# A change to a kernel

A Trainium2 kernel in raw Bass. Each change is traced through the code before it is run; then its result is given, and at the end why.

## The inputs

From the reference program:

~~~python
kernel_name = 'mk_xattn_ffn_d2_seqx_r8_2a8dde'
~~~

The reference program's inputs, by name, type and shape:

~~~text
x: float32 [2, 512, 128]
ctx_1024: float32 [2, 154, 128]
mask_BxS2_bk0: bool [2, 154]
L0_xattn_Wq: float32 [128, 128]
L0_xattn_bq: float32 [128]
L0_xattn_Wk: float32 [128, 128]
L0_xattn_bk: float32 [128]
L0_xattn_Wv: float32 [128, 128]
L0_xattn_bv: float32 [128]
L0_xattn_Wo: float32 [128, 128]
L0_xattn_bo: float32 [128]
L0_xattn_gamma: float32 [128]
L0_xattn_beta: float32 [128]
L0_ffn_wf: float32 [128, 128]
L0_ffn_uf: float32 [128, 128]
L0_ffn_bf: float32 [128]
L0_ffn_wi: float32 [128, 128]
L0_ffn_ui: float32 [128, 128]
L0_ffn_bi: float32 [128]
L0_ffn_wc: float32 [128, 128]
L0_ffn_uc: float32 [128, 128]
L0_ffn_bc: float32 [128]
L0_ffn_wo: float32 [128, 128]
L0_ffn_uo: float32 [128, 128]
L0_ffn_bo: float32 [128]
L0_ffn_in_c: float32 [128]
L1_xattn_Wq: float32 [128, 128]
L1_xattn_bq: float32 [128]
L1_xattn_Wkv: float32 [128, 256]
L1_xattn_bkv: float32 [256]
L1_xattn_Wo: float32 [128, 128]
L1_xattn_bo: float32 [128]
L1_ffn_Wg: float32 [128, 8]
L1_ffn_bg: float32 [8]
L1_ffn_W1: float32 [8, 128, 256]
L1_ffn_b1: float32 [8, 256]
L1_ffn_W2: float32 [8, 256, 128]
L1_ffn_b2: float32 [8, 128]
~~~

## The kernel

This version passes the check below. Parts that the changes do not touch are left out, as marked.

~~~python
from contextlib import ExitStack
import concourse.bass as bass
from concourse import mybir
P = 128
NB = 2
NJ = 4
T = NJ * P
TK = 154
KB = 32
TKP = P + KB
KR = TK - P
H = 16
HD = P // H
# ... lines 14 to 20 stand in the diff
BP = 64
EPS_LN = 1e-5
EPS_DEN = 1e-6
MASKED = -3e38
QK_SCALE = float(HD) ** -0.5
SLOTS = ((0, 0), (0, 1), (1, 0), (1, 1), (0, 2), (2, 0))
ROW_MASK = len(SLOTS) * HD
ROW_MAX = ROW_MASK + 1
ROWS_SCORE = ROW_MASK + 1
# ... lines 30 to 37 left out
AX = mybir.AxisListType
# ... lines 39 to 43 left out
R_BK0, R_BV0, R_BV1 = R_BG + E, R_BG + E + P, R_BG + E + 2 * P
N_ROWS = R_BV1 + P
# ... lines 46 to 57 stand in the diff
            return ctx.enter_context(nc.sbuf_tensor(name, shape, dt))
        bank = [ctx.enter_context(nc.psum_tensor(f"bank{i}", [P, 512], F32)) for i in range(8)]
        def sem(name):
            return ctx.enter_context(nc.semaphore(name))
# ... lines 62 to 64 left out
        mask_u = sb("mask_u", [1, NB, TKP], U8)
        mask_b = sb("mask_b", [1, NB, TKP], BF16)
# ... lines 67 to 71 left out
        row = sb("row", [P, N_ROWS])
# ... lines 73 to 81 left out
        pick_e = sb("pick_e", [3 * E, E, P], BF16)
        ident = sb("ident", [P, P])
# ... lines 84 to 92 left out
        gate1 = sb("gate1", [P, 3])
# ... lines 94 to 99 stand in the diff
        rstd = sb("rstd", [P, N_LN, NB, NJ])
        neg_mean = sb("neg_mean", [P, N_LN, NB, NJ])
        mean_rstd = sb("mean_rstd", [P, N_LN, NB, NJ])
        k0 = sb("k0", [P, NB, 2, P])
        k0_b = sb("k0_b", [P, NB, 2, P])
        k0_m = sb("k0_m", [P, NB, 2, P])
        k0_e = sb("k0_e", [P, NB, 2, P])
# ... lines 107 to 111 left out
        a_f = sb("a_f", [P, NB, T])
        q_m = sb("q_m", [P, NB, T])
        q_e = sb("q_e", [P, NB, T])
# ... lines 115 to 117 left out
        r_t = sb("r_t", [P, NB, NJ, P])
# ... lines 119 to 121 left out
        g_act = sb("g_act", [P, NB, 3, T])
# ... lines 123 to 125 left out
        cell = y_t[:].rearrange("p b j d -> p b (j d)")
# ... lines 127 to 130 left out
        s_n = a_n
# ... lines 132 to 154 stand in the diff
        e_n = z_n
        e_f = z_f
        e_h = sb("e_h", [P, NB, T], F32R)
# ... lines 158 to 169 left out
        hit2w = sb("hit2w", [P, NB, NJ, E])
# ... lines 171 to 183 stand in the diff
        ld_ctx = sem("ld_ctx")
        ld_row = sem("ld_row")
        ld_col = sem("ld_col")
        ld_mask = sem("ld_mask")
# ... lines 188 to 206 left out
        mask_ready = sem("mask_ready")
# ... lines 208 to 223 left out
        k_stacked = [sem(f"k_stacked{b}") for b in range(NB)]
# ... lines 225 to 256 left out
        q_stacked = [sem(f"q_stacked{b}") for b in range(NB)]
        score_mm = sem("score_mm")
        max_taken = sem("max_taken")
        nm_parts = sem("nm_parts")
        nm_tr = sem("nm_tr")
        nm_f_ready = sem("nm_f_ready")
# ... lines 263 to 270 stand in the diff
        o_f_ready = sem("o_f_ready")
# ... lines 272 to 285 left out
        comb_tr = sem("comb_tr")
        comb_f_ready = sem("comb_f_ready")
        comb_b_mm = sem("comb_b_mm")
        comb_b_ready = sem("comb_b_ready")
# ... lines 290 to 295 left out
        y_mm = sem("y_mm")
        y_f_ready = sem("y_f_ready")
        y_tr = sem("y_tr")
        res_ready = sem("res_ready")
# ... lines 300 to 316 stand in the diff
            for b in range(NB):
                sp.dma_start(x_t[:, b], x[b].rearrange("(p j) d -> p j d", j=NJ)).then_inc(ld_x[b], 16)
            sp.dma_start(row[:], rows.partition_broadcast(P)).then_inc(ld_row, 16)
# ... lines 320 to 325 left out
            sp.wait_ge(mask_ready, 1)
# ... lines 327 to 357 left out
        def _(pool):
            steps = [0]
            def link(ins):
                steps[0] += 1
                ins.then_inc(pool_step, 1)
                pool.wait_ge(pool_step, steps[0])
# ... lines 364 to 370 left out
            def rstd_of(n, b):
                k = n * NB + b
                pool.wait_ge(var_ready, k + 1)
                link(pool.tensor_tensor(rstd[:, n, b], vare[:, n, b], m_half[:], ALU.pow))
                pool.tensor_tensor(mean_rstd[:, n, b], neg_mean[:, n, b], rstd[:, n, b], ALU.mult)\
                    .then_inc(rstd_ready, 1)
            def weight_lo(k):
                pool.wait_ge(w_hi, k + 1)
                w, h, lo = (w1_s, w1_h, w1_l) if k < 4 else (w2_s, w2_h, w2_l)
# ... lines 380 to 394 left out
            pool.tensor_tensor(k_part[:, :, 2], k_r1[:], k_part[:, :, 1], ALU.subtract).then_inc(k_parts, 1)
            for b in range(NB):
                rstd_of(LN_R, b)
            for b in range(NB):
                rstd_of(LN_X1, b)
# ... lines 400 to 417 stand in the diff
            pool.wait_ge(w_lo, 4)
# ... lines 419 to 432 left out
            pool.tensor_tensor(b2_part[:, 2], b2_r[:], b2_part[:, 1], ALU.subtract).then_inc(b2_ready, 1)
            for k in range(4, 8):
                weight_lo(k)
            def hidden_lo(b, e):
                for c in range(HC):
# ... lines 438 to 441 left out
                    if g >= NH:
# ... lines 443 to 449 stand in the diff
                hidden_lo(0, e)
# ... lines 451 to 453 left out
        def _(act):
            act.dma_start(ctx_t[:, :, 0:TK], ctxt).then_inc(ld_ctx, 16)
            act.dma_start(wc_s[:], w_ctx).then_inc(ld_ctx, 16)
            act.dma_start(col[:], cols).then_inc(ld_col, 16)
            act.dma_start(mask_u[:, :, 0:TK], mask).then_inc(ld_mask, 16)
            def copy_out(src, dst, ready, n, done):
                act.wait_ge(ready, n)
                nc.scalar.activation(dst, src, ACT.Copy).then_inc(done, 1)
# ... lines 462 to 512 left out
            nc.scalar.activation(uo_half[:], wf_s[:, 7 * P:8 * P], ACT.Copy, scale=0.5).then_inc(uo_ready, 1)
# ... lines 514 to 516 left out
            for b in range(NB):
# ... lines 518 to 523 stand in the diff
                    if step == 0 and g == 2:
                        copy_out(bank[7][:], z_f[:, 1], z_tr, 2, z_f_ready)
# ... lines 526 to 537 left out
            def max_out(b, k):
# ... lines 539 to 558 stand in the diff
                    nc.scalar.activation(e_f[:, b], first, ACT.Copy).then_inc(e_f_ready, 1)
                elif piece == T_GATE:
# ... lines 561 to 574 stand in the diff
                    g = n * HC + c
                    act.wait_ge(h1_mm, g + 1)
                    if g >= NH:
                        act.wait_ge(y_mm, (g - NH) // HC + 1)
                        n_pool, n_dve = lo_counts(g - NH + 1)
                        act.wait_ge(hid_lo_pool, n_pool)
                        if n_dve:
                            act.wait_ge(hid_lo_dve, n_dve)
                    v = e * HC + c
                    nc.scalar.activation(hid[:, g % NH], bank[RING[g % 4]][:], ACT.Relu,
                                         bias=col[:, C_B1 + v:C_B1 + v + 1], scale=1.0).then_inc(hid_full, 1)
            def hidden_hi(n):
# ... lines 587 to 615 stand in the diff
                for j in range(NJ):
                    last = pe.transpose(dst[:, j * P:(j + 1) * P], src[:, j], ident[:])
# ... lines 618 to 640 left out
            def numerator(b):
# ... lines 642 to 647 left out
                for j in range(NJ):
                    o = bank[4 + b][:, j * P:(j + 1) * P]
                    pe.matmul(o, a_f[:, b, j * P:(j + 1) * P], ident[:], start=j == 0, stop=False,
                              skip_group_check=True)
# ... lines 652 to 697 left out
            for b in range(NB):
                pe.matmul(bank[b][:], uo_half[:], cell[:, 1], start=False, stop=True).then_inc(h_mm, 1)
# ... lines 700 to 706 left out
            for b in range(NB):
                pe.wait_ge(s_ready, b + 1)
                pe.wait_ge(s_ready_act, b + 1)
# ... lines 710 to 746 stand in the diff
                if i < HG:
                    last = pe.matmul(o[:], k_stack[BP * b:BP * b + ROWS_ALL, hq * HG + i, 0:P],
                                     q_stack[BP * b:BP * b + ROWS_ALL, hq * HG + i], start=True, stop=True)
                else:
                    for g in range(HG):
# ... lines 752 to 787 stand in the diff
                    pe.wait_ge(o_f_ready, b + 1)
                    for j in range(NJ):
                        last = pe.matmul(second[:, j * P:(j + 1) * P], o_f[:, b, j * P:(j + 1) * P],
                                         w3_s[:, P:2 * P], start=True, stop=True)
                    last.then_inc(att1_mm, 1)
                elif piece == T_IN:
                    pe.wait_ge(e_ready, b + 1)
                    transposes(first, e_n[:, b], e_tr)
                elif piece == T_GATE:
                    pe.wait_ge(e_f_ready, b + 1)
                    for j in range(NJ):
                        last = pe.matmul(second[:, j * E:(j + 1) * E], e_f[:, b, j * P:(j + 1) * P],
                                         w3_s[:, 2 * P:2 * P + E], start=True, stop=True)
                    last.then_inc(logit_mm, 1)
                elif piece == T_COMB:
                    pe.wait_ge(comb_ready, b + 1)
                    pe.wait_ge(e_l_ready, b + 1)
                    comb_ps = first[0:3 * E, 0:T // 2].bitcast(BF16)
                    for j in range(NJ):
                        last = pe.transpose(comb_ps[:, j * P:(j + 1) * P], comb_part[:, b, j], ident_b[:])
                    last.then_inc(comb_tr, 1)
            def comb_spread(n):
                b, e = divmod(n, E)
                if e == 0:
# ... lines 812 to 818 stand in the diff
                if e == 0:
                    pe.wait_ge(e_l_ready, b + 1)
# ... lines 821 to 827 stand in the diff
                    wh, wl = w1_h[:, e, c * P:(c + 1) * P], w1_l[:, e, c * P:(c + 1) * P]
                    pe.matmul(o, wh, e_h[:, b], start=True, stop=False)
                    pe.matmul(o, wh, e_l[:, b], start=False, stop=False)
# ... lines 831 to 837 stand in the diff
                        pe.matmul(y, b2_part[:, k], comb_f[:, b], start=k == 0, stop=False)
                for c in range(HC):
                    g = n * HC + c
                    pe.wait_ge(hid_hi[c], n + 1)
                    n_pool, n_dve = lo_counts(g + 1)
                    pe.wait_ge(hid_lo_pool, n_pool)
                    if n_dve:
                        pe.wait_ge(hid_lo_dve, n_dve)
# ... lines 846 to 849 left out
                last.then_inc(y_mm, 1)
# ... lines 851 to 893 stand in the diff
                    comb_spread(n + 1)
# ... lines 895 to 898 left out
        def _(dve):
            steps = [0]
            def link(ins):
                steps[0] += 1
                ins.then_inc(dve_step, 1)
                dve.wait_ge(dve_step, steps[0])
            def ln_stats(n, b, src):
# ... lines 906 to 912 left out
                dve.tensor_scalar(vare[:, n, b], mv[:, n, b, :, 1], EPS_LN, None, ALU.add).then_inc(var_ready, 1)
# ... lines 914 to 920 left out
            def by_tile(ap):
                return ap.rearrange("p (j d) -> p j d", j=NJ)
            dve.memset(ctx_t[:, :, TK:TKP], 0.0).then_inc(pad_ready, 1)
            dve.memset(eps_den[:], EPS_DEN).then_inc(eps_ready, 1)
# ... lines 925 to 931 stand in the diff
            for g in range(HG):
                last = dve.tensor_copy(ctx_rep[:, :, g], ctx_t[:, :, P:TKP])
# ... lines 934 to 936 left out
# ... lines 937 to 949 stand in the diff
                dve.tensor_tensor(k0_b[:, b, 0], bank[b][:, 0:P], row[:, R_BK0:R_BK0 + P], ALU.add)
# ... lines 951 to 954 left out
                dve.tensor_tensor(v0[:, b, 1, 0:P], bank[2 + b][:, P:2 * P], row[:, R_BV0:R_BV0 + P],
                                  ALU.add).then_inc(v0_ready, 1)
            def keys_phi(b):
                dve.wait_ge(k0_exp, b + 1)
                dve.scalar_tensor_tensor(out=k0[:, b], in0=k0_b[:, b], scalar=1.0, in1=k0_e[:, b],
                                         op0=ALU.add, op1=ALU.max).then_inc(k0_ready, 1)
# ... lines 961 to 967 left out
            def reciprocal(b):
                dve.wait_ge(den_ready, b + 1)
                dve.reciprocal(rden[:, b], den[:, b]).then_inc(rden_ready, 1)
# ... lines 971 to 994 left out
            dve.tensor_scalar(c0_half[:], col[:, C_INC:C_INC + 1], 0.5, None, ALU.mult).then_inc(gate_c_ready, 1)
# ... lines 996 to 1004 stand in the diff
                                                scalar=mv[:, LN_R, 0, j, 0:1], in1=gamma[:, j],
                                                op0=ALU.subtract, op1=ALU.mult)
# ... lines 1007 to 1035 left out
            for b in range(NB):
                dve.wait_ge(h_tr, b + 1)
                dve.tensor_tensor(x2[:, b], by_tile(bank[6 + b][:]), x1[:, b], ALU.add).then_inc(x2_ready, 1)
# ... lines 1039 to 1042 left out
            for b in range(NB):
# ... lines 1044 to 1046 left out
                dve.tensor_copy(q_part[:, b, 0], q1[:, b]).then_inc(q_parts, 1)
                dve.wait_ge(q_parts, 3 * b + 1)
                link(dve.tensor_tensor(q_r1[:, b], q1[:, b], q_part[:, b, 0], ALU.subtract))
# ... lines 1050 to 1090 stand in the diff
                    dve.tensor_tensor(x3[:, b], by_tile(second[:]), x2_bo[:, b], ALU.add).then_inc(x3_ready, 1)
                    dve.wait_ge(x3_ready, b + 1)
                    ln_stats(LN_X3, b, x3[:, b])
                elif piece == T_IN:
                    ln_apply(LN_X3, b, x3, e_n).then_inc(e_ready, 1)
# ... lines 1096 to 1131 left out
            def hidden(n):
                for c in range(HC):
# ... lines 1134 to 1136 left out
                    dve.wait_ge(comb_b_ready, n + 1)
                    dve.tensor_tensor(h, h, comb_b[:, n % NCB], ALU.mult).then_inc(weighted, 1)
                    if c == 0:
                        dve.wait_ge(weighted, g + 1)
                        dve.tensor_copy(hid_h[:, g % NH], h).then_inc(hid_hi[0], 1)
            def hidden_lo(n):
                if not lo_on_pool(n % E, 1):
                    g = n * HC + 1
                    dve.wait_ge(hid_hi[1], n + 1)
                    dve.tensor_tensor(hid_l[:, g % NH], hid[:, g % NH], hid_h[:, g % NH].bitcast(F32),
# ... lines 1147 to 1165 stand in the diff
def kernel(**inputs):
# ... lines 1167 to 1193 left out
    for name, v in laid.items():
        v = np.ascontiguousarray(v)
        arrays[f"in_{name}"] = v
        args.append(nc.dram_tensor(f"in_{name}", v.shape, mybir.dt.from_np(v.dtype), kind="ExternalInput").ap())
    args.append(nc.dram_tensor("out_x", (NB, T, P), F32, kind="ExternalOutput").ap())
# ... lines 1199 to 1201 left out
~~~

## The check

Each version is built for the chip and then run in the instruction-level simulator with its race detector on. The run must end, and the outputs must be finite and agree with the reference within bounds. A version can fail by a data race, a semaphore race, a deadlock, NaN or inf, wrong values, a read of memory that it has not written, or a refusal by the build. The simulator fills memory that was never written with NaN and refuses most reads of bytes that still belong to an earlier tile. The race detector takes semaphore waits and drains, with what follows from them, as order. Queue order serves between TensorE's matmuls and transposes, except in the row-tile case below; on another engine it does not order a compute instruction's write after an earlier compute instruction's read, whatever the distance. It also counts as data races, when nothing orders them, two engines on one PSUM bank and 32-partition quadrant, reads included; two matmuls from different row tiles of one tiling mode into one bank and quadrant; and two Pool instructions in which different Q7 cores both read or both write the same 16 partitions, the cores being counted from each operand's start partition. A wait on an engine's compute instruction covers its earlier compute instructions. Most reads of SBUF or PSUM bytes last written under another tensor's name are refused, padding included.

## Change 1, to the kernel above

~~~diff
--- before.py
+++ after.py
@@ -14,7 +14,6 @@
 HG = 4
 HQ = H // HG
 GW = 32
-HQA = GW // (HD + 1)
 HALVES = ((0, 9), (9, 7))
 E = 8
 HC = 2
@@ -46,12 +45,15 @@
 LN_X, LN_R, LN_X1, LN_X2, LN_X3 = range(5)
 N_LN = 5
 NJ_DVE = 2
-T_OUT, T_NORM, T_PROJ, T_IN, T_GATE, T_COMB = range(6)
-TAIL_UNITS = (3, 6, 9, 13, 16)
-TAIL_PE = {0: T_OUT, 1: T_NORM, 2: T_PROJ, 4: T_IN, 5: T_GATE, 7: T_COMB}
-TAIL_ACT = {1: T_PROJ, 4: T_IN, 5: T_GATE, 7: T_COMB}
-TAIL_DVE = {0: T_NORM, 2: T_PROJ, 3: T_IN, 5: T_GATE}
-TAIL_LN = 3
+T_NORM0, T_NORM1, T_NORM2, T_NORM3, T_TURN, T_PROJ, T_IN, T_GATE, T_COMB = range(9)
+TAIL_UNITS = {4: T_NORM0, 5: T_NORM1, 6: T_NORM2, 7: T_NORM3, 9: T_TURN, 11: T_PROJ, 14: T_IN, 17: T_GATE}
+TAIL_PE = {0: (T_NORM0, T_NORM1), 1: (T_NORM2, T_NORM3), 2: (T_TURN,), 3: (T_PROJ,), 5: (T_IN,), 6: (T_GATE,),
+           7: (T_COMB,)}
+TAIL_ACT = {2: (T_PROJ,), 5: (T_IN,), 6: (T_GATE,), 7: (T_COMB,)}
+TAIL_DVE = {0: (T_NORM0, T_NORM1), 1: (T_NORM2, T_NORM3), 3: (T_PROJ,), 4: (T_IN,), 6: (T_GATE,)}
+TAIL_LN = 4
+LN_X3_UNIT = 13
+LAG = 4
 def two_blocks(nc, x, ctxt, mask, w_ctx, w_l0, w_ffn, w_l1, cols, rows, w1, w2, b2, out):
     with ExitStack() as ctx:
         def sb(name, shape, dt=F32):
@@ -94,6 +96,7 @@
         c0_half = sb("c0_half", [P, 1])
         eps_den = sb("eps_den", [P, 1])
         v_done = sb("v_done", [1, 1])
+        o_done = sb("o_done", [1, 1])
         stats = sb("stats", [P, N_LN, NB, NJ, 6])
         mv = sb("mv", [P, N_LN, NB, NJ, 2])
         vare = sb("vare", [P, N_LN, NB, NJ])
@@ -132,23 +135,28 @@
         s_f = a_f
         q1 = q_m
         q_r1 = q_e
-        q_part = sb("q_part", [P, NB, 3, T], BF16)
+        hid_h = sb("hid_h", [P, NB * 3, T], F32R)
+        hid_l = sb("hid_l", [P, NB * 3, T], F32R)
+        q_part = g_act[:, 0].bitcast(BF16).rearrange("p s (b t) -> p b s t", b=NB)
         q_stack = sb("q_stack", [P, H, T], BF16)
-        k1 = sb("k1", [P, NB, TKP])
-        k_r1 = sb("k_r1", [P, NB, TKP])
-        k_part = sb("k_part", [P, NB, 3, TKP], BF16)
+        k1 = g_act[:, 0, 1, 0:NB * TKP].rearrange("p (b k) -> p b k", b=NB)
+        k_r1 = g_act[:, 0, 2, 0:NB * TKP].rearrange("p (b k) -> p b k", b=NB)
+        k_part = g_act[:, 1, 1].bitcast(BF16)[:, 0:NB * 3 * TKP].rearrange("p (b s k) -> p b s k", b=NB, s=3)
         k_stack = sb("k_stack", [P, H, TKP], BF16)
         v1 = k0_m
-        v_a = sb("v_a", [P, NB, H, GW])
-        v_b = sb("v_b", [P, NB, HQ, HG * GW])
+        v1f = k0_e
+        v_a = sb("v_a", [P, NB, HQ, HG, HG * GW], F32R)
+        v_b = sb("v_b", [P, NB, HQ, HG * GW], F32R)
         nmax = sb("nmax", [P, NB, NJ, H])
         nm_r1 = sb("nm_r1", [P, NB, NJ, H])
         nm_part = [sb(f"nm_part{k}", [P, NB, NJ, 3, n], BF16) for k, (_, n) in enumerate(HALVES)]
         nm_f = [sb(f"nm_f{k}", [3 * n, T], BF16) for k, (_, n) in enumerate(HALVES)]
-        o_ev = (q_m, q_e)
         NPR = NB * 3
         prob = g_act[:].rearrange("p s g t -> p (s g) t")
-        rsum = sb("rsum", [P, NB, NJ, H])
+        prob_h, prob_l = hid_h, hid_l
+        o_ev = ((q_m[:, 0], q_m[:, 1], q_e[:, 0], q_e[:, 1]), (a_f[:, 0], a_f[:, 1], cell[:, 0], cell[:, 1]))
+        o_sum = r_t[:].rearrange("p b j d -> p b (j d)").rearrange("p b (q n d) -> p b q n d", q=HQ, d=HD)
+        rsum = sb("rsum", [P, NB, HQ, NJ * HG])
         o_t = z_n
         o_f = z_f
         x3 = r_t
@@ -171,13 +179,11 @@
         comb = sb("comb", [P, NB, NJ, E])
         comb_r = sb("comb_r", [P, NB, NJ, E])
         comb_part = sb("comb_part", [P, NB, NJ, 3, E], BF16)
-        comb_f = sb("comb_f", [3 * E, NB, T], BF16)
+        comb_f = k0[0:3 * E].rearrange("p b c d -> p (b c d)").bitcast(BF16).rearrange("p (b t) -> p b t", b=NB)
         NCB = 3
         comb_b = w1_s[:].rearrange("p e h -> p (e h)")[:, 0:NCB * T].rearrange("p (n t) -> p n t", t=T)
         NH = NPR
         hid = prob
-        hid_h = sb("hid_h", [P, NH, T], F32R)
-        hid_l = sb("hid_l", [P, NH, T], F32R)
         y_f = q_m
         res = x1
         ld_x = [sem(f"ld_x{b}") for b in range(NB)]
@@ -263,8 +269,14 @@
         nm_stacked = [[sem(f"nm_stacked{b}_{k}") for k in range(2)] for b in range(NB)]
         st_mm = sem("st_mm")
         prob_ready = sem("prob_ready")
+        prob_hi_act = sem("prob_hi_act")
+        prob_hi_dve = sem("prob_hi_dve")
+        prob_lo_pool = sem("prob_lo_pool")
+        prob_lo_dve = sem("prob_lo_dve")
         pv_mm = sem("pv_mm")
         o_ev_ready = sem("o_ev_ready")
+        o_normed = sem("o_normed")
+        o_summed = sem("o_summed")
         o_turned = sem("o_turned")
         o_ready = sem("o_ready")
         o_tr = sem("o_tr")
@@ -300,17 +312,50 @@
         stored = sem("stored")
         UPB = H + HQ
         UNITS = [(hq, i) for hq in range(HQ) for i in range(HG + 1)]
+        UNITS_ALL = NB * UPB
         RING = (0, 1, 6, 7)
-        PAIR = ((4, 5), (2, 3))
-        MAX_GROUPS = [[(g, min(3, h0 + n - g)) for g in range(h0, h0 + n, 3)] for h0, n in HALVES]
-        NG = NJ * sum(len(m) for m in MAX_GROUPS)
-        def head_col(hq):
-            return (HD + 1) * (hq % HQA)
+        PV = (4, 5)
+        TB = (2, 3)
+        XP = ((4, 5), (2, 3))
+        GROUPS = [(b, k, j, g, min(3, h0 + n - g)) for b in range(NB) for k, (h0, n) in enumerate(HALVES)
+                  for j in range(NJ) for g in range(h0, h0 + n, 3)]
+        END = [[sum(v[:2] <= (b, k) for v in GROUPS) for k in range(2)] for b in range(NB)]
+        ITEMS = []
+        for n in range(END[0][0], len(GROUPS)):
+            ITEMS.append(n)
+            for b in range(NB):
+                for k in range(2):
+                    if n + 1 == END[b][k] + 2:
+                        ITEMS.append((b, k))
+        ITEMS.append((1, 1))
+        ALONE = 7
+        PER_UNIT = {u: 2 if u % 3 == 2 else 1 for u in range(UNITS_ALL)}
+        def items_after(u):
+            lo = ALONE + sum(PER_UNIT[v] for v in range(u)) if u >= 0 else 0
+            return range(lo, min(len(ITEMS), lo + (PER_UNIT[u] if u >= 0 else ALONE)))
+        def bank_of(n):
+            return RING[n % 4] if n < END[0][0] else TB[ITEMS.index(n) % 2]
+        def hi_on_act(u):
+            b, n = divmod(u, UPB)
+            return n % 5 != 4 if b == 0 else n % 2 == 0
+        def p_lo_on_pool(u):
+            b, n = divmod(u, UPB)
+            return n % 5 != 3 if b == 0 else n % 5 not in (1, 3)
+        def hi_counts(n):
+            at = [hi_on_act(u) for u in range(n)]
+            return sum(at), n - sum(at)
+        def p_lo_counts(n):
+            at = [p_lo_on_pool(u) for u in range(n)]
+            return sum(at), n - sum(at)
         def lo_on_pool(e, c):
             return c == 0 or e % 2 == 0
         def lo_counts(n):
             at = [lo_on_pool(v // HC % E, v % HC) for v in range(n)]
             return sum(at), n - sum(at)
+        def wait_both(engine, sem_a, sem_b, counts):
+            for s_, n in zip((sem_a, sem_b), counts):
+                if n:
+                    engine.wait_ge(s_, n)
         block = ctx.enter_context(nc.Block())
         @block.sync
         def _(sp):
@@ -400,18 +445,20 @@
             pool.wait_ge(v_pad, 1)
             for b in range(NB):
                 pool.wait_ge(v1_ready, b + 1)
-                for hq in range(HQ):
-                    c0 = head_col(hq)
-                    s = slice(hq * HG * HD, (hq + 1) * HG * HD)
-                    link(pool.tensor_tensor(v_a[:, b, hq * HG:(hq + 1) * HG, c0:c0 + HD],
-                                            v1[:, b, 0, s].rearrange("p (g d) -> p g d", d=HD),
-                                            row[:, R_BV1 + s.start:R_BV1 + s.stop].rearrange("p (g d) -> p g d", d=HD),
-                                            ALU.add))
-                    for g in range(HG):
-                        q = slice(KB * g, KB * g + KB)
-                        f = slice((hq * HG + g) * HD, (hq * HG + g + 1) * HD)
-                        link(pool.tensor_tensor(v_b[q, b, hq, GW * g + c0:GW * g + c0 + HD], v1[q, b, 1, f],
-                                                row[q, R_BV1 + f.start:R_BV1 + f.stop], ALU.add))
+                bv = row[:, R_BV1:R_BV1 + P].rearrange("p (o d) -> p o d", o=1).broadcast_to([P, 2, P])
+                link(pool.tensor_tensor(v1f[:, b], v1[:, b], bv, ALU.add))
+                for g in range(HG):
+                    whole = v1f[:, b, 0].rearrange("p (q g d) -> p q g d", g=HG, d=HD)[:, :, g]
+                    hi = v_a[:, b, :, g, GW * g:GW * g + HD]
+                    link(pool.tensor_copy(hi, whole))
+                    link(pool.tensor_tensor(v_a[:, b, :, g, GW * g + HD + 1:GW * g + 2 * HD + 1], whole,
+                                            hi.bitcast(F32), ALU.subtract))
+                    q = slice(KB * g, KB * g + KB)
+                    whole = v1f[q, b, 1].rearrange("p (q g d) -> p q g d", g=HG, d=HD)[:, :, g]
+                    hi = v_b[q, b, :, GW * g:GW * g + HD]
+                    link(pool.tensor_copy(hi, whole))
+                    link(pool.tensor_tensor(v_b[q, b, :, GW * g + HD + 1:GW * g + 2 * HD + 1], whole,
+                                            hi.bitcast(F32), ALU.subtract))
             pool.memset(v_done[:], 0.0).then_inc(v_ready, 1)
             for k in range(0, 4):
                 weight_lo(k)
@@ -443,7 +490,20 @@
                         pool.wait_ge(y_mm, (g - NH) // HC + 1)
                     pool.tensor_tensor(hid_l[:, g % NH], hid[:, g % NH], hid_h[:, g % NH].bitcast(F32),
                                        ALU.subtract).then_inc(hid_lo_pool, 1)
-            rstd_of(LN_X3, 0)
+            for u in range(UNITS_ALL):
+                if u == UPB + LN_X3_UNIT:
+                    rstd_of(LN_X3, 0)
+                if not p_lo_on_pool(u):
+                    continue
+                n_act, n_dve = hi_counts(u + 1)
+                if hi_on_act(u):
+                    pool.wait_ge(prob_hi_act, n_act)
+                else:
+                    pool.wait_ge(prob_hi_dve, n_dve)
+                if u >= NPR:
+                    pool.wait_ge(pv_mm, u - NPR + 1)
+                pool.tensor_tensor(prob_l[:, u % NPR], prob[:, u % NPR], prob_h[:, u % NPR].bitcast(F32),
+                                   ALU.subtract).then_inc(prob_lo_pool, 1)
             for e in range(E):
                 if e == TAIL_LN:
                     rstd_of(LN_X3, 1)
@@ -518,6 +578,8 @@
                 normalise(LN_X1, b, lambda b, j: x1[:, b, j], z_n, z_ready_act)
                 if b == 0:
                     copy_out(bank[6][:], z_f[:, 0], z_tr, 1, z_f_ready)
+            for b in range(NB):
+                act.wait_ge(k_stacked[b], 16 * (len(SLOTS) + 2))
             for step in range(NB):
                 bias = gate0 if step == 0 else gate1
                 for g in range(3):
@@ -539,20 +601,26 @@
                 n = 3 * HALVES[k][1]
                 if b == 1:
                     act.wait_ge(nm_stacked[0][k], 16)
-                copy_out(bank[2 + k][0:n, 0:T // 2].bitcast(BF16), nm_f[k][:], nm_tr, 2 * b + k + 1, nm_f_ready)
-            def exps(b, n):
-                u = b * UPB + n
+                src = bank[TB[ITEMS.index((b, k)) % 2]]
+                copy_out(src[0:n, 0:T // 2].bitcast(BF16), nm_f[k][:], nm_tr, 2 * b + k + 1, nm_f_ready)
+            def exps(u):
                 act.wait_ge(st_mm, u + 1)
                 if u >= NPR:
-                    act.wait_ge(pv_mm, u - NPR + 1)
+                    wait_both(act, prob_lo_pool, prob_lo_dve, p_lo_counts(u - NPR + 1))
                 nc.scalar.activation(prob[:, u % NPR], bank[RING[u % 4]][:], ACT.Exp).then_inc(prob_ready, 1)
+            def prob_hi(u):
+                if hi_on_act(u):
+                    act.wait_ge(prob_ready, u + 1)
+                    if u >= NPR:
+                        act.wait_ge(pv_mm, u - NPR + 1)
+                    nc.scalar.activation(prob_h[:, u % NPR], prob[:, u % NPR], ACT.Copy).then_inc(prob_hi_act, 1)
+            def group_out(m):
+                b, hq = divmod(m, HQ)
+                act.wait_ge(pv_mm, b * UPB + (hq + 1) * (HG + 1))
+                nc.scalar.activation(o_ev[b][hq], bank[PV[m % 2]][:], ACT.Copy).then_inc(o_ev_ready, 1)
             def tail(b, piece):
-                first, second = (bank[i][:] for i in PAIR[b])
-                if piece == T_OUT:
-                    act.wait_ge(pv_mm, (b + 1) * UPB)
-                    nc.scalar.activation(o_ev[0][:, b], first, ACT.Copy)
-                    nc.scalar.activation(o_ev[1][:, b], second, ACT.Copy).then_inc(o_ev_ready, 1)
-                elif piece == T_PROJ:
+                first = bank[TB[0]][:]
+                if piece == T_PROJ:
                     copy_out(first, o_f[:, b], o_tr, b + 1, o_f_ready)
                 elif piece == T_IN:
                     copy_out(first, e_h[:, b], e_tr, b + 1, e_h_ready)
@@ -561,14 +629,14 @@
                     act.wait_ge(gap_ready, b + 1)
                     nc.scalar.activation(gap_e[:, b], gap[:, b], ACT.Exp).then_inc(gap_exp, 1)
                 elif piece == T_COMB:
-                    copy_out(bank[PAIR[b][0]][0:3 * E, 0:T // 2].bitcast(BF16), comb_f[:, b], comb_tr, b + 1,
+                    copy_out(bank[TB[0]][0:3 * E, 0:T // 2].bitcast(BF16), comb_f[:, b], comb_tr, b + 1,
                              comb_f_ready)
             def spread_comb(n):
                 b = n // E
                 act.wait_ge(comb_b_mm, n + 1)
                 if n >= NCB:
                     act.wait_ge(weighted, (n - NCB + 1) * HC)
-                nc.scalar.activation(comb_b[:, n % NCB], bank[PAIR[b][1]][:], ACT.Copy).then_inc(comb_b_ready, 1)
+                nc.scalar.activation(comb_b[:, n % NCB], bank[XP[b][1]][:], ACT.Copy).then_inc(comb_b_ready, 1)
             def hidden(n):
                 b, e = divmod(n, E)
                 for c in range(HC):
@@ -587,29 +655,33 @@
                 g = n * HC + 1
                 act.wait_ge(weighted, g + 1)
                 nc.scalar.activation(hid_h[:, g % NH], hid[:, g % NH], ACT.Copy).then_inc(hid_hi[1], 1)
-            for k in range(2):
-                max_out(0, k)
-            for n in range(UPB):
-                exps(0, n)
-            for k in range(2):
-                max_out(1, k)
-            for n in range(UPB):
-                if n in TAIL_UNITS:
-                    tail(0, TAIL_UNITS.index(n))
-                exps(1, n)
+            act.wait_ge(q_stacked[1], 16 * (len(SLOTS) + 1))
+            for u in range(-1, UNITS_ALL + LAG + 1):
+                if 0 <= u < UNITS_ALL:
+                    exps(u)
+                if 0 <= u - 1 < UNITS_ALL:
+                    prob_hi(u - 1)
+                if u < UNITS_ALL:
+                    for i in items_after(u):
+                        if isinstance(ITEMS[i], tuple):
+                            max_out(*ITEMS[i])
+                m, late = divmod(u - LAG - 1, HG + 1)
+                if late == HG and m >= 0:
+                    group_out(m)
+                if u - UPB in TAIL_UNITS:
+                    tail(0, TAIL_UNITS[u - UPB])
             tail(0, T_COMB)
-            tail(1, T_OUT)
             for n in range(NB * E + 1):
                 if n < NB * E:
                     spread_comb(n)
                     hidden(n)
-                    if n in TAIL_ACT:
-                        tail(1, TAIL_ACT[n])
+                    for k in TAIL_ACT.get(n, ()):
+                        tail(1, k)
                 if n >= 1:
                     hidden_hi(n - 1)
-                if n >= 1 and n % E == 2 and n > E:
-                    copy_out(bank[PAIR[0][0]][:], y_f[:, 0], y_mm, E, y_f_ready)
-            copy_out(bank[PAIR[1][0]][:], y_f[:, 1], y_mm, NB * E, y_f_ready)
+                if n == E + 2:
+                    copy_out(bank[XP[0][0]][:], y_f[:, 0], y_mm, E, y_f_ready)
+            copy_out(bank[XP[1][0]][:], y_f[:, 1], y_mm, NB * E, y_f_ready)
         @block.tensor
         def _(pe):
             def transposes(dst, src, done):
@@ -710,37 +782,42 @@
                 transposes(bank[2 + b], s_n[:, b], s_tr)
                 pe.wait_ge(s_f_ready, b + 1)
                 pe.matmul(bank[4 + b][:], w3_s[:, 0:P], s_f[:, b], start=True, stop=True).then_inc(q1_mm, 1)
-            def scores(b, ring):
-                n = b * NG
-                for k, groups in enumerate(MAX_GROUPS):
-                    for j in range(NJ):
-                        for h0, nh in groups:
-                            m = n - b * NG
-                            if m >= len(ring):
-                                pe.wait_ge(max_taken, n - len(ring) + 1)
-                            for i in range(nh):
-                                last = pe.matmul(bank[ring[m % len(ring)]][:, i * TK:(i + 1) * TK],
-                                                 q_stack[BP * b:BP * b + ROWS_SCORE, h0 + i, j * P:(j + 1) * P],
-                                                 k_stack[BP * b:BP * b + ROWS_SCORE, h0 + i, 0:TK],
-                                                 start=True, stop=True)
-                            last.then_inc(score_mm, 1)
-                            n += 1
-                            yield None
+            def scores(n):
+                b, _, j, h0, nh = GROUPS[n]
+                for i in range(nh):
+                    last = pe.matmul(bank[bank_of(n)][:, i * TK:(i + 1) * TK],
+                                     q_stack[BP * b:BP * b + ROWS_SCORE, h0 + i, j * P:(j + 1) * P],
+                                     k_stack[BP * b:BP * b + ROWS_SCORE, h0 + i, 0:TK], start=True, stop=True)
+                last.then_inc(score_mm, 1)
             def max_turn(b, k):
                 pe.wait_ge(nm_parts, 2 * b + k + 1)
-                h0, n = HALVES[k]
-                nm_ps = bank[2 + k][0:3 * n, 0:T // 2].bitcast(BF16)
+                nm_ps = bank[TB[ITEMS.index((b, k)) % 2]][0:3 * HALVES[k][1], 0:T // 2].bitcast(BF16)
                 for j in range(NJ):
                     last = pe.transpose(nm_ps[:, j * P:(j + 1) * P], nm_part[k][:, b, j], ident_b[:])
                 last.then_inc(nm_tr, 1)
-            def st(b, n):
-                u = b * UPB + n
+            def item(i):
+                if i >= 2:
+                    before = ITEMS[i - 2]
+                    if isinstance(before, tuple):
+                        pe.wait_ge(nm_f_ready, 2 * before[0] + before[1] + 1)
+                    else:
+                        pe.wait_ge(max_taken, before + 1)
+                it = ITEMS[i]
+                if isinstance(it, tuple):
+                    max_turn(*it)
+                else:
+                    if it == END[0][1]:
+                        pe.wait_ge(q_stacked[1], 16 * (len(SLOTS) + 1))
+                        pe.wait_ge(k_stacked[1], 16 * (len(SLOTS) + 2))
+                    scores(it)
+            def st(u):
+                b, n = divmod(u, UPB)
                 hq, i = UNITS[n]
                 pe.wait_ge(nm_stacked[b][0], 16)
-                if min(hq * HG + i, H - 1) >= HALVES[1][0] or hq * HG + HG > HALVES[1][0]:
+                if hq * HG + (i if i < HG else HG - 1) >= HALVES[1][0]:
                     pe.wait_ge(nm_stacked[b][1], 16)
                 if u < 4:
-                    pe.wait_ge(max_taken, NG)
+                    pe.wait_ge(max_taken, END[0][0])
                 else:
                     pe.wait_ge(prob_ready, u - 3)
                 o = bank[RING[u % 4]]
@@ -752,36 +829,34 @@
                         last = pe.matmul(o[KB * g:KB * g + KB], k_stack[BP * b:BP * b + ROWS_ALL, hq * HG + g, P:TKP],
                                          q_stack[BP * b:BP * b + ROWS_ALL, hq * HG + g], start=True, stop=True)
                 last.then_inc(st_mm, 1)
-            def pv(b, n):
-                u = b * UPB + n
+            def pv(u):
+                b, n = divmod(u, UPB)
                 hq, i = UNITS[n]
-                o = bank[PAIR[b][hq // HQA]]
-                pe.wait_ge(prob_ready, u + 1)
-                if n == 0 and b == 0:
+                m = b * HQ + hq
+                o = bank[PV[m % 2]]
+                if u == 0:
                     pe.wait_ge(v_ready, 1)
                     pe.wait_ge(q_parts, 3 * NB)
-                if i < HG:
-                    last = pe.matmul(o[GW * i:GW * i + GW], v_a[:, b, hq * HG + i], prob[:, u % NPR],
-                                     start=hq % HQA == 0, stop=False, skip_group_check=True)
-                else:
-                    last = pe.matmul(o[:], v_b[:, b, hq], prob[:, u % NPR], start=False,
-                                     stop=hq % HQA == HQA - 1 or hq == HQ - 1, skip_group_check=True)
+                if i == 0 and m >= 2:
+                    pe.wait_ge(o_ev_ready, m - 1)
+                wait_both(pe, prob_hi_act, prob_hi_dve, hi_counts(u + 1))
+                wait_both(pe, prob_lo_pool, prob_lo_dve, p_lo_counts(u + 1))
+                for part in (prob_h, prob_l):
+                    last = pe.matmul(o[:], v_a[:, b, hq, i] if i < HG else v_b[:, b, hq], part[:, u % NPR],
+                                     start=i == 0 and part is prob_h, stop=i == HG and part is prob_l)
                 last.then_inc(pv_mm, 1)
-            LAG = 3
-            def attend(b, n):
-                if n < UPB:
-                    st(b, n)
-                if n >= LAG:
-                    pv(b, n - LAG)
             def tail(b, piece):
-                first, second = (bank[i] for i in PAIR[b])
-                if piece == T_OUT:
-                    pe.wait_ge(o_ev_ready, b + 1)
-                    for k, dst in enumerate((first, second)):
-                        for j in range(NJ):
-                            last = pe.transpose(dst[:, j * P:(j + 1) * P], o_ev[k][:, b, j * P:(j + 1) * P], ident[:])
+                first, second = (bank[i] for i in TB)
+                if piece <= T_NORM3:
+                    hq = piece - T_NORM0
+                    pe.wait_ge(o_ev_ready, b * HQ + hq + 1)
+                    if hq >= 2:
+                        pe.wait_ge(o_summed, b * HQ + hq - 1)
+                    for j in range(NJ):
+                        last = pe.transpose(bank[TB[hq % 2]][:, j * P:(j + 1) * P],
+                                            o_ev[b][hq][:, j * P:(j + 1) * P], ident[:])
                     last.then_inc(o_turned, 1)
-                elif piece == T_NORM:
+                elif piece == T_TURN:
                     pe.wait_ge(o_ready, b + 1)
                     transposes(first, o_t[:, b], o_tr)
                 elif piece == T_PROJ:
@@ -812,7 +887,7 @@
                     pe.wait_ge(comb_f_ready, b + 1)
                 else:
                     pe.wait_ge(comb_b_ready, n)
-                pe.matmul(bank[PAIR[b][1]][:], pick_e[:, e], comb_f[:, b], start=True, stop=True)\
+                pe.matmul(bank[XP[b][1]][:], pick_e[:, e], comb_f[:, b], start=True, stop=True)\
                   .then_inc(comb_b_mm, 1)
             def up(n):
                 b, e = divmod(n, E)
@@ -821,7 +896,7 @@
                 for c in range(HC):
                     g = n * HC + c
                     if g == 0:
-                        pe.wait_ge(prob_ready, NB * UPB)
+                        pe.wait_ge(prob_ready, UNITS_ALL)
                     if g >= 4:
                         pe.wait_ge(hid_full, g - 3)
                     o = bank[RING[g % 4]][:]
@@ -831,7 +906,7 @@
                     pe.matmul(o, wl, e_h[:, b], start=False, stop=True).then_inc(h1_mm, 1)
             def down(n):
                 b, e = divmod(n, E)
-                y = bank[PAIR[b][0]][:]
+                y = bank[XP[b][0]][:]
                 if e == 0:
                     pe.wait_ge(b2_ready, 1)
                     for k in range(3):
@@ -851,43 +926,33 @@
             def y_turn(b):
                 pe.wait_ge(y_f_ready, b + 1)
                 for j in range(NJ):
-                    last = pe.transpose(bank[PAIR[b][1]][:, j * P:(j + 1) * P], y_f[:, b, j * P:(j + 1) * P], ident[:])
+                    last = pe.transpose(bank[XP[b][1]][:, j * P:(j + 1) * P], y_f[:, b, j * P:(j + 1) * P], ident[:])
                 last.then_inc(y_tr, 1)
             pe.wait_ge(q_stacked[0], 16 * (len(SLOTS) + 1))
             pe.wait_ge(k_stacked[0], 16 * (len(SLOTS) + 2))
             pe.wait_ge(x2_ready, NB)
-            half = NJ * len(MAX_GROUPS[0])
-            for m, _ in enumerate(scores(0, RING)):
-                if m == half + 3:
-                    max_turn(0, 0)
-            max_turn(0, 1)
-            pe.wait_ge(nm_f_ready, 2)
-            pe.wait_ge(q_stacked[1], 16 * (len(SLOTS) + 1))
-            pe.wait_ge(k_stacked[1], 16 * (len(SLOTS) + 2))
-            other = scores(1, PAIR[1])
-            for n in range(UPB + LAG):
-                attend(0, n)
-                next(other, None)
-                if n % 5 == 4:
-                    next(other, None)
-            for _ in other:
-                pass
-            pe.wait_ge(max_taken, 2 * NG)
-            max_turn(1, 0)
-            max_turn(1, 1)
-            pe.wait_ge(nm_f_ready, 4)
-            for n in range(UPB + LAG):
-                attend(1, n)
-                if n in TAIL_UNITS:
-                    tail(0, TAIL_UNITS.index(n))
+            for n in range(END[0][0]):
+                if n >= 4:
+                    pe.wait_ge(max_taken, n - 3)
+                scores(n)
+            for u in range(-1, UNITS_ALL + LAG):
+                if 0 <= u < UNITS_ALL:
+                    st(u)
+                if u >= LAG:
+                    pv(u - LAG)
+                if u < UNITS_ALL:
+                    for i in items_after(u):
+                        item(i)
+                if u - UPB in TAIL_UNITS:
+                    tail(0, TAIL_UNITS[u - UPB])
             tail(0, T_COMB)
             pe.wait_ge(w_lo, 8)
             comb_spread(0)
             for n in range(NB * E + 2):
                 if n < NB * E:
                     up(n)
-                if n in TAIL_PE:
-                    tail(1, TAIL_PE[n])
+                for k in TAIL_PE.get(n, ()):
+                    tail(1, k)
                 if n >= 2:
                     down(n - 2)
                 if n + 1 < NB * E:
@@ -925,7 +990,7 @@
             dve.memset(v0[:, :, :, P:P + 1], 1.0)
             dve.memset(ones_b[:], 1.0)
             link(dve.memset(mask_b[:], MASKED))
-            link(dve.memset(v_a[:], 0.0))
+            link(dve.memset(v_a[:].bitcast(F32), 0.0))
             dve.wait_ge(ld_x[0], 16)
             ln_stats(LN_X, 0, x_t[:, 0])
             dve.wait_ge(ld_ctx, 32)
@@ -937,13 +1002,14 @@
             dve.wait_ge(ld_col, 16)
             dve.tensor_scalar(bq0_1[:], col[:, C_BQ0:C_BQ0 + 1], 1.0, None, ALU.add)
             dve.tensor_scalar(bq0_neg[:], col[:, C_BQ0:C_BQ0 + 1], -1.0, None, ALU.mult).then_inc(bq0_ready, 1)
-            link(dve.memset(v_b[:], 0.0))
-            for hq in range(HQ):
-                c = head_col(hq) + HD
-                dve.memset(v_a[:, :, hq * HG:(hq + 1) * HG, c:c + 1], 1.0)
-                for g in range(HG):
-                    last = dve.memset(v_b[KB * g:KB * g + KB, :, hq, GW * g + c:GW * g + c + 1], 1.0)
+            link(dve.memset(v_b[:].bitcast(F32), 0.0))
+            for g in range(HG):
+                dve.memset(v_a[:, :, :, g, GW * g + HD:GW * g + HD + 1].bitcast(F32), 1.0)
+                last = dve.memset(v_b[KB * g:KB * g + KB, :, :, GW * g + HD:GW * g + HD + 1].bitcast(F32), 1.0)
             last.then_inc(v_pad, 1)
+            dve.wait_ge(ld_mask, 16)
+            dve.tensor_scalar(mask_b[:, :, 0:TK], mask_u[:, :, 0:TK], MASKED, None, ALU.mult)\
+               .then_inc(mask_ready, 1)
             dve.wait_ge(ld_row, 16)
             def keys_values(b):
                 dve.wait_ge(ctx_a_mm, b + 1)
@@ -996,9 +1062,6 @@
             for b in range(NB):
                 dve.wait_ge(att0_mm, b + 1)
                 ln_stats(LN_R, b, by_tile(bank[4 + b][:]))
-            dve.wait_ge(ld_mask, 16)
-            dve.tensor_scalar(mask_b[:, :, 0:TK], mask_u[:, :, 0:TK], MASKED, None, ALU.mult)\
-               .then_inc(mask_ready, 1)
             gamma = row[:, R_GAMMA:R_GAMMA + P].rearrange("p (o d) -> p o d", o=1).broadcast_to([P, NJ, P])
             for j in range(NJ):
                 last = dve.scalar_tensor_tensor(out=r_t[:, 0, j], in0=bank[4][:, j * P:(j + 1) * P],
@@ -1050,41 +1113,56 @@
                 dve.tensor_copy(q_part[:, b, 1], q_r1[:, b]).then_inc(q_parts, 1)
                 dve.wait_ge(q_parts, 3 * b + 2)
                 dve.tensor_tensor(q_part[:, b, 2], q_r1[:, b], q_part[:, b, 1], ALU.subtract).then_inc(q_parts, 1)
-            def maxima(b, ring):
-                n = b * NG
-                for k, groups in enumerate(MAX_GROUPS):
-                    for j in range(NJ):
-                        for h0, nh in groups:
-                            dve.wait_ge(score_mm, n + 1)
-                            src = bank[ring[(n - b * NG) % len(ring)]][:, 0:nh * TK]
-                            dve.tensor_reduce(nmax[:, b, j, h0:h0 + nh], src.rearrange("p (h k) -> p h k", k=TK),
-                                              AX.X, ALU.max, negate=True).then_inc(max_taken, 1)
-                            n += 1
+            def maximum(n):
+                b, k, j, h0, nh = GROUPS[n]
+                dve.wait_ge(score_mm, n + 1)
+                src = bank[bank_of(n)][:, 0:nh * TK]
+                dve.tensor_reduce(nmax[:, b, j, h0:h0 + nh], src.rearrange("p (h k) -> p h k", k=TK),
+                                  AX.X, ALU.max, negate=True).then_inc(max_taken, 1)
+                if n + 1 == END[b][k]:
                     h0, nh = HALVES[k]
                     whole, rest, part = nmax[:, b, :, h0:h0 + nh], nm_r1[:, b, :, h0:h0 + nh], nm_part[k][:, b]
-                    dve.wait_ge(max_taken, n)
+                    dve.wait_ge(max_taken, n + 1)
                     link(dve.tensor_copy(part[:, :, 0], whole))
                     link(dve.tensor_tensor(rest, whole, part[:, :, 0], ALU.subtract))
                     link(dve.tensor_copy(part[:, :, 1], rest))
                     dve.tensor_tensor(part[:, :, 2], rest, part[:, :, 1], ALU.subtract).then_inc(nm_parts, 1)
+            def prob_hi(u):
+                if not hi_on_act(u):
+                    dve.wait_ge(prob_ready, u + 1)
+                    if u >= NPR:
+                        dve.wait_ge(pv_mm, u - NPR + 1)
+                    dve.tensor_copy(prob_h[:, u % NPR], prob[:, u % NPR]).then_inc(prob_hi_dve, 1)
+            def prob_lo(u):
+                if not p_lo_on_pool(u):
+                    n_act, n_dve = hi_counts(u + 1)
+                    if hi_on_act(u):
+                        dve.wait_ge(prob_hi_act, n_act)
+                    else:
+                        dve.wait_ge(prob_hi_dve, n_dve)
+                    if u >= NPR:
+                        dve.wait_ge(pv_mm, u - NPR + 1)
+                    dve.tensor_tensor(prob_l[:, u % NPR], prob[:, u % NPR], prob_h[:, u % NPR].bitcast(F32),
+                                      ALU.subtract).then_inc(prob_lo_dve, 1)
             def tail(b, piece):
-                first, second = (bank[i] for i in PAIR[b])
-                if piece == T_NORM:
-                    dve.wait_ge(o_turned, b + 1)
-                    view = [t[:].rearrange("p (j g c) -> p j g c", j=NJ, g=HG) for t in (first, second)]
-                    for hq in range(HQ):
-                        c = head_col(hq) + HD
-                        last = dve.reciprocal(rsum[:, b, :, hq * HG:(hq + 1) * HG], view[hq // HQA][:, :, :, c])
-                    link(last)
-                    for j in range(NJ):
-                        for hq in range(HQ):
-                            c0 = head_col(hq)
-                            dst = o_t[:, b, j, hq * HG * HD:(hq + 1) * HG * HD].rearrange("p (g d) -> p g d", d=HD)
-                            last = dve.tensor_tensor(dst, view[hq // HQA][:, j, :, c0:c0 + HD],
-                                                     rsum[:, b, j, hq * HG:(hq + 1) * HG]
-                                                     .rearrange("p (g o) -> p g o", o=1)
-                                                     .broadcast_to([P, HG, HD]), ALU.mult)
-                    last.then_inc(o_ready, 1)
+                first, second = (bank[i] for i in TB)
+                if piece <= T_NORM3:
+                    hq = piece - T_NORM0
+                    dve.wait_ge(o_turned, b * HQ + hq + 1)
+                    view = bank[TB[hq % 2]][:].rearrange("p (n c) -> p n c", c=GW)
+                    dve.tensor_copy(o_sum[:, b, hq], view[:, :, HD + 1:2 * HD + 1])
+                    link(dve.reciprocal(rsum[:, b, hq], view[:, :, HD]))
+                    dve.tensor_tensor(o_sum[:, b, hq], view[:, :, 0:HD], o_sum[:, b, hq], ALU.add)\
+                       .then_inc(o_summed, 1)
+                    dve.wait_ge(o_summed, b * HQ + hq + 1)
+                    f = slice(hq * HG * HD, (hq + 1) * HG * HD)
+                    dve.tensor_tensor(o_t[:, b, :, f].rearrange("p j (g d) -> p j g d", d=HD),
+                                      o_sum[:, b, hq].rearrange("p (j g) d -> p j g d", j=NJ),
+                                      rsum[:, b, hq].rearrange("p (j g o) -> p j g o", j=NJ, o=1)
+                                      .broadcast_to([P, NJ, HG, HD]), ALU.mult).then_inc(o_normed, 1)
+                    if piece == T_NORM3:
+                        dve.wait_ge(o_normed, (b + 1) * HQ)
+                        dve.memset(o_done[:], 0.0).then_inc(o_ready, 1)
                 elif piece == T_PROJ:
                     dve.wait_ge(att1_mm, b + 1)
                     dve.wait_ge(x2_bo_ready, b + 1)
@@ -1147,19 +1225,28 @@
                                       ALU.subtract).then_inc(hid_lo_dve, 1)
             def finish(b):
                 dve.wait_ge(y_tr, b + 1)
-                dve.tensor_tensor(res[:, b], by_tile(bank[PAIR[b][1]][:]), x3[:, b], ALU.add).then_inc(res_ready, 1)
+                dve.tensor_tensor(res[:, b], by_tile(bank[XP[b][1]][:]), x3[:, b], ALU.add).then_inc(res_ready, 1)
             dve.tensor_copy(iota_f[:], iota_u[:])
-            maxima(0, RING)
-            maxima(1, PAIR[1])
-            for k in range(T_COMB):
-                tail(0, k)
+            for n in range(END[0][0]):
+                maximum(n)
+            for u in range(-1, UNITS_ALL + 1):
+                if 0 <= u < UNITS_ALL:
+                    prob_hi(u)
+                if u >= 1:
+                    prob_lo(u - 1)
+                if u < UNITS_ALL:
+                    for i in items_after(u):
+                        if not isinstance(ITEMS[i], tuple):
+                            maximum(ITEMS[i])
+                if u - UPB in TAIL_UNITS:
+                    tail(0, TAIL_UNITS[u - UPB])
             for n in range(NB * E + 1):
                 if n < NB * E:
                     hidden(n)
                 if n >= 1:
                     hidden_lo(n - 1)
-                if n in TAIL_DVE:
-                    tail(1, TAIL_DVE[n])
+                for k in TAIL_DVE.get(n, ()):
+                    tail(1, k)
                 if n == E + 3:
                     finish(0)
             finish(1)
~~~

### Trace

1. Hunks in order.
   - Constants: HQA goes; the T_* pieces, TAIL_* tables, TAIL_LN=4, LN_X3_UNIT=13 and LAG=4 change.
   - Buffers: o_done is new. q_part, k1, k_r1 and k_part become views of g_act. v1f = k0_e. v_a grows, and v_a and v_b are F32R. comb_f becomes a view of k0. prob_h and prob_l are hid_h and hid_l. o_ev and o_sum alias q_m, q_e, a_f, cell and r_t.
   - Semaphores: prob_hi_*, prob_lo_*, o_normed, o_summed.
   - Schedule: GROUPS, END, ITEMS, bank_of, PV=(4,5), TB=(2,3), XP.
   - Pool: v_a and v_b are filled as high and low parts; a loop forms prob_l.
   - Act: k_stacked waits before the gates, then prob_hi, group_out and a merged loop.
   - PE: item, st, pv and tail in a merged loop.
   - DVE: mask_b moves earlier; maximum, prob_hi, prob_lo, new normalisation, merged loop.

2. Space. v_a goes from 2*16*32*4 = 4096 to 2*4*4*128*4 = 16384 bytes, +12288. Removed: q_part 6144, k1 and k_r1 2560, k_part 1920, comb_f 2048, in all 12672. The total does not grow, apart from small padding for o_done.

3. View shapes. g_act[:,0] is 3 x 512 fp32, so 3 x 1024 bf16, split as b=2, t=512: q_part fits. k_part needs 960 of 1024 bf16. k1 takes 320 of 512. comb_f needs 1024 bf16, and k0 has 512 fp32. All fit.

4. Does a gate overwrite k1, k_r1 or k_part while Pool or a DMA still reads them? Act first runs `act.wait_ge(k_stacked[b], 16 * (len(SLOTS) + 2))` for both b. That is 128, the full count that PE also uses, and the stacking DMAs follow k_parts. The Trainium skill's DMA page says only the full count means all data landed. The wait covers the sources. Could it hang? The mask DMA needs mask_ready, and that DVE instruction now stands before the ld_row wait, ahead of any gate. The SP order after it is left out.

5. Does exps(0) overwrite q_part under its DMA? Act waits q_stacked[1] at 112, and st(0), which exps awaits, comes after PE's q_stacked[0] wait. Covered.

6. Pool value fill. `link` orders every step. v1f is written whole, then hi is copied and lo = whole - hi goes to columns 32g+9..32g+16, with the one at 32g+8. The DVE views use 0:8, 8 and 9:17 of each 32. These agree. The memset through bitcast(F32) writes exact 0 and 1; no printed line shows the builder objecting.

7. ITEMS by hand. Each (b,k) has 3 groups x 4 j = 12, so END = [[12,24],[36,48]]. ITEMS runs over n = 12..47 (36 entries). (0,0) follows n=13 at index 2, (0,1) follows n=25 at index 15, and (1,0) follows n=37 at index 28. (1,1) is appended at index 39. Group 47 has index 38, bank TB[0]=2. (1,1) has index 39, bank TB[1]=3.

8. When items are issued: through unit u the count is 7 + (u+1) + (u+1)//3. Index 2 falls at u=-1. Index 15 falls at u=6, before st(11), the first unit to need nm_stacked[0][1]. Index 28 falls at u=16, before st(20). Index 39 needs a count of 40, met at u=24 (7+25+8), before st(31).

9. Is there a cycle between PE, Act and DVE? exps(u) needs lo(u-6). pv(u-4) needs hi and lo of u-4, made in DVE iteration u-3 or on Pool. DVE prob_hi(u) needs pv(u-6), issued in PE iteration u-2. group_out(m) is at u=5m+9 and needs pv(5m+4), issued at PE u=5m+8. The Pool wait at u=33 needs var_ready from the DVE T_PROJ tail at u=31. Each want points back in time; no cycle appears.

10. Bank reuse inside ITEMS: item(i) waits for the reader of ITEMS[i-2], max_taken for a group and nm_f_ready for a turn. For i=4 that is nm_f_ready 1, for i=17 nm_f_ready 2, for i=30 nm_f_ready 3. What waits for nm_f_ready 4, the reader of index 39? There is no index 41, so the next writer of bank 3 must be checked.

11. The next writer. At PE u=24: st(24), pv(20), item(39), then tail(0, T_NORM0), since TAIL_UNITS has 4. T_NORM0 writes bank 2. Its last reader there is maximum(47); max_turn(1,1) waited nm_parts 4, which DVE raises after max_taken 48. Bank 2 is ordered.

12. At PE u=25: st(25), pv(21), no items left, then tail(0, T_NORM1). With hq=1 it runs `pe.wait_ge(o_ev_ready, b * HQ + hq + 1)`, that is 2; `if hq >= 2` skips o_summed. It then transposes o_ev[0][1] into bank TB[1]=3, all 128 partitions. Act reads bank 3, rows 0:21, in max_out(1,1) (`src = bank[TB[ITEMS.index((b, k)) % 2]]`), after nm_tr 4, in its u=24 iteration following exps(24).

13. Does any PE wait before T_NORM1 cover that Act read?
   - o_ev_ready 2 is group_out(1), at Act u=14: earlier.
   - st(25) waits prob_ready 22, that is exps(21): earlier. It has n=5, heads below 9, so it waits only nm_stacked[1][0], fed by (1,0). nm_stacked[1][1], which would imply the copy, is first awaited at st(31).
   - pv(21) waits the hi and lo counts of units 0..21, produced by Act, DVE or Pool from exps up to 21: earlier. Its i is 1, so there is no o_ev wait.
   - pv(20) waits o_ev_ready 3, group_out(2) at Act u=19: earlier.
   - The first PE wait that implies max_out(1,1) is st(28), prob_ready 25 being exps(24), and even that instruction precedes max_out; exps(25) follows it, so st(29) is the first.

   Nothing orders Act's read of bank 3 before PE's transpose into it. In the earlier code `pe.wait_ge(nm_f_ready, 4)` stood before the second block of units, and the diff removes it. The Trainium skill's PSUM page has a TensorE write with a ScalarE read of one bank and quadrant as a collision, and asks for a guard by bank.

14. Remaining places. PV banks: m >= 2 waits o_ev_ready m-1, the reader of the bank's previous group; ordered. T_NORM2 and T_NORM3 wait o_summed 1 and 2, and o_summed follows the link on the reciprocal. prob slots: exps waits the lo parts of u-6, whose making follows the hi part; prob_h and prob_l wait pv_mm. comb_f in k0 is written long after attention 0.

15. Weighing. No hang or illegal shape turned up. The open pair is definite: max_out(1,1) reading bank 3, quadrant 0, against the T_NORM1 transposes for b=0. No wait chain exists on any schedule, so a detector working from waits should report it even if Act usually wins the gap. The forecast is a data race on PSUM bank 3.

Verdict before the run: it fails with a data race (chance of passing: 7 in 100).

### Result

The version failed with a data race.

~~~text
PsumBankConflict: PSUM bank conflict (core 0): Activation READ(bank3) and the earlier PE WRITE(bank3) both use PSUM bank 3, partitions 0-31, and nothing orders them: the earlier instruction is PE instruction #324 and engine Activation is only synchronized with PE instructions through #313.
Prior Instruction I-1597 :  PE Matmult out=[dt.float32@bank3_set+384:[[512, 128], [1, 128]]] in=[dt.float32@ident_set:[[128, 128], [1, 128]], dt.float32@q_m_set+896:[[1024, 128], [1, 128]]] start_tensor_calc=True stop_tensor_calc=True is_transpose=True tile_size=(128, 128) tile_position=(0, 0)  update:S[o_turned]++1
Current Instruction I-685 : ACT Activation wait:S[nm_tr]>=4 out=[dt.bfloat16@nm_f1_set:[[512, 21], [1, 512]]] in=[dt.bfloat16@bank3_set:[[1024, 21], [1, 512]], 0, 1, 0] func=ActivationFunctionType.Copy  update:S[nm_f_ready]++1
~~~

## Trying a fix

Step 13 found it. The message's `bank3_set+384` write from `q_m_set+896` (PE #324) is the j=3 transpose of T_NORM1 for b=0; the Activation read into `nm_f1_set`, waiting `nm_tr` 4, is `max_out(1, 1)`. PE must await its `nm_f_ready` 4.

~~~diff
--- before.py
+++ after.py
@@ -851,4 +851,6 @@
                     hq = piece - T_NORM0
                     pe.wait_ge(o_ev_ready, b * HQ + hq + 1)
+                    if hq == 1:
+                        pe.wait_ge(nm_f_ready, 2 * NB)
                     if hq >= 2:
                         pe.wait_ge(o_summed, b * HQ + hq - 1)
~~~

The wait puts T_NORM1 after the last reader of bank 3. Act reaches that copy at u=24 needing only PE work through u=24, so PE waiting at u=25 closes no cycle; for b=1 the count is already met. Bank 2 was covered by `nm_parts` 4. No space is added. The main risk is a second fault in the later tail or FFN, hidden by this early stop; passing is likelier than not. Chance of passing: 77 in 100.

The patched version deadlocked.

~~~text
DeadlockException: Deadlock detected!
simulate(): machine quiescent with 19 timeline(s) still parked — deadlock:
  core 0 I-109: parked on SemWait { wait: SyncWait { sync_type: semaphore, id: 229, ant_name: Some("res_ready"), wait_mode: sem_ge_imm, wait_value: Some(1), wait_reg: None }, receive_overhead_ns: 0 }
  core 0 I-1992: parked on SemWait { wait: SyncWait { sync_type: semaphore, id: 214, ant_name: Some("comb_ready"), wait_mode: sem_ge_imm, wait_value: Some(2), wait_reg: None }, receive_overhead_ns: 12 }
  core 0 I-2883: parked on SemWait { wait: SyncWait { sync_type: semaphore, id: 223, ant_name: Some("hid_hi1"), wait_mode: sem_ge_imm, wait_value: Some(6), wait_reg: None }, receive_overhead_ns: 7 }
  core 0 I-2885: parked on DeviceAcquire { device: Engine { engine: DVE, component: WAIT_STAGE }, role: OTHER, parts: DeviceParts { mask: 65535, mode: 0 } }
[cut]
~~~

### A second try, on top of the first

The bank 3 conflict is gone; the first cause was right, and a cycle that the early stop hid now shows. `comb_ready` 2 is PE's T_COMB for b=1. `hid_hi1` 6 is DVE's `hidden_lo(5)`, in its iteration n=6 before the T_GATE tail. Act raises that count in `hidden_hi(5)`, which at n=6 follows its own T_GATE tail, and that waits `gap_ready` 2, likely raised by DVE's T_GATE. The message is cut before any Act wait. The lines at fault are the new TAIL_ACT and TAIL_DVE: T_GATE moved from n=5, where `hidden_lo(4)` is Pool's, to n=6, where DVE does it. A repair must raise `hid_hi1` before Act waits for the tail. Swapping the two on Act frees every n from this parity and keeps the schedule.

~~~diff
--- before.py
+++ after.py
@@ -676,8 +676,8 @@
                     spread_comb(n)
                     hidden(n)
-                    for k in TAIL_ACT.get(n, ()):
-                        tail(1, k)
                 if n >= 1:
                     hidden_hi(n - 1)
+                for k in TAIL_ACT.get(n, ()):
+                    tail(1, k)
                 if n == E + 2:
                     copy_out(bank[XP[0][0]][:], y_f[:, 0], y_mm, E, y_f_ready)
~~~

`hidden_hi(5)` waits only `weighted` 12, from DVE's `hidden(5)` one iteration earlier, so DVE gets past `hidden_lo(5)` to T_GATE and Act's tail can finish. At n=2, 5 and 7 the earlier wait also points to a past DVE iteration. Slot reuse stays guarded by the waits in `hidden`. No space or count changes. What remains is a fault in the second FFN half, not yet run; its bank 2 and 3 reuse looks ordered through `comb_f_ready` 2. Chance of passing: 83 in 100.

The patched version passed the check.

The run confirms both repairs together in the simulator; the patched version was not run on a chip. The wait cures the race: `T_NORM1` loses its freedom to start before Act's copy, and for b=1 the count is already met. The swap leaves every tail piece in its iteration and breaks the cycle by letting the tail follow `hidden_hi(n - 1)`. That `gap_ready` closed that cycle rests on left-out lines. The second try's "must" is too strong: as far as the printed lines show, running DVE's `T_GATE` tail ahead of `hidden_lo(5)` would break the same cycle.

## Why change 1 failed

The PSUM page's rule decides the race: a TensorE write and a ScalarE read of one bank and quadrant need a guard. Before change 1, `pe.wait_ge(nm_f_ready, 4)` gave it. On a chip an overlap gives wrong data and `PSUM_COLLISION`; a transpose landing first destroys the maxima.

The deadlock's rule: an engine must not block on a peer's step while withholding a signal the peer awaits before that step.

The trace in hindsight. The forecast was right about the first failure. Steps 12 and 13 decided it.

Step 13 is false in "st(29) is the first": `T_NORM3` at u = 27 waits `o_ev_ready` 4, and `group_out(3)` is issued at Act u = 24 after `max_out(1, 1)`. Even `pv(24)` at u = 28, waiting for the high part of 24, comes before st(29). All these lie after u = 25, so the finding stands.

Step 9 is false in placing the high part of u-4 in DVE iteration u-3 or on Pool: Act makes it in its iteration u-3, or DVE in its iteration u-4. Both still point back in time.

Step 9 is also false in "no cycle appears", and step 15 in "No hang": the expert loop was not traced, and the first try's run deadlocked there.

Steps 4 and 14 rest partly on left-out lines, the SP order and the readers of `k0`. The patched version's pass settles those doubts for the simulator only.

To carry over. When a separate phase is merged into a rotating schedule and its closing wait is removed, take the last item on each PSUM bank and find the wait by which the next writer, in whatever code it stands, covers that item's reader. When a step moves to another iteration, trace each engine's order there again, since the work beside it may belong to a different engine.
